# Lower window limit in the edge-range check, and a table-write wait in the general aggregation branch

A Trainium2 kernel in raw Bass, reviewed for correctness before it was run.

## The reference

~~~python
import numpy as np
import jax
import jax.numpy as jnp
def _softmax(x, axis=-1):
    return jax.nn.softmax(x, axis=axis)
def _gelu(x):
    return jax.nn.gelu(x, approximate=True)
def _silu(x):
    return jax.nn.silu(x)
def _sigmoid(x):
    return jax.nn.sigmoid(x)
def _layernorm(x, axis=-1, eps=1e-05):
    m = jnp.mean(x, axis=axis, keepdims=True)
    v = jnp.var(x, axis=axis, keepdims=True)
    return (x - m) / jnp.sqrt(v + eps)
def _scatter_add(tgt, idx, src, axis=0):
    return tgt.at[idx].add(src)
def _segment_sum(src, seg, n):
    return jax.ops.segment_sum(src, seg, n)
kernel_name = 'mk_gnn_resnorm_d1_gnn_r8_422397'
def setup_inputs(seed: int=0):
    np.random.seed(seed)
    _w = jnp.asarray
    def _rec_inputs():
        import jax
        import jax.numpy as jnp
        _gk = jax.random.key(seed)
        x = -6.415e-05 + 1 * jax.random.normal(jax.random.fold_in(_gk, 1), (1250, 512), jnp.float32)
        src = jax.random.randint(jax.random.fold_in(_gk, 2), (40000,), 0, 1250, jnp.int32)
        dst = jax.random.randint(jax.random.fold_in(_gk, 3), (40000,), 0, 1250, jnp.int32)
        _o = jnp.argsort(dst, stable=True)
        src = src[_o]
        dst = dst[_o]
        edge_weight1 = -0.00598325 + 0.997157 * jax.random.normal(jax.random.fold_in(_gk, 12), (40000, 1), jnp.float32)
        return (x, src, dst, edge_weight1)
    x, src, dst, edge_weight1 = _rec_inputs()
    def _L0_gnn_setup():
        import jax, jax.numpy as jnp
        import numpy as np
        N, D, E, L = (2500, 512, 20000, 4)
        BN_EPS = 1e-05
        def _gine_layer(x, src, dst, edge_attr, eps, We, be, W1, b1, gamma, beta, W2, b2):
            e = edge_attr @ We + be
            m = jax.nn.relu(x[src] + e)
            agg = jax.ops.segment_sum(m, dst, num_segments=x.shape[0])
            h = ((1.0 + eps) * x + agg) @ W1 + b1
            mu = jnp.mean(h, axis=0)
            var = jnp.mean(jnp.square(h - mu), axis=0)
            h = (h - mu) * jax.lax.rsqrt(var + BN_EPS) * gamma + beta
            h = jax.nn.relu(h)
            return jax.nn.relu(h @ W2 + b2)
        key = jax.random.key(seed)
        ks = jax.random.split(key, 10)
        x = jax.random.normal(ks[0], (N, D), dtype=jnp.float32)
        edge_index = jax.random.randint(ks[1], (2, E), 0, N, dtype=jnp.int64)
        edge_attr = jax.random.normal(ks[2], (E, 1), dtype=jnp.float32)
        s1 = 1.0 / np.sqrt(D)
        params = {'eps': jnp.zeros((L,), jnp.float32), 'We': jax.random.normal(ks[3], (L, 1, D), jnp.float32) * 1.0, 'be': jnp.zeros((L, D), jnp.float32), 'W1': jax.random.normal(ks[4], (L, D, D), jnp.float32) * s1, 'b1': jnp.zeros((L, D), jnp.float32), 'gamma': jnp.ones((L, D), jnp.float32), 'beta': jnp.zeros((L, D), jnp.float32), 'W2': jax.random.normal(ks[5], (L, D, D), jnp.float32) * s1, 'b2': jnp.zeros((L, D), jnp.float32)}
        return {'x': x, 'edge_index': edge_index, 'edge_attr': edge_attr, **params}
    _L0_gnn_all = _L0_gnn_setup()
    _L0_gnn_in = {k: v for k, v in _L0_gnn_all.items() if k in ('eps', 'We', 'be', 'W1', 'b1', 'gamma', 'beta', 'W2', 'b2')}
    del _L0_gnn_all
    return {'x': x, 'src': src, 'dst': dst, 'edge_weight1': edge_weight1, 'L0_gnn_eps': _L0_gnn_in['eps'], 'L0_gnn_We': _L0_gnn_in['We'], 'L0_gnn_be': _L0_gnn_in['be'], 'L0_gnn_W1': _L0_gnn_in['W1'], 'L0_gnn_b1': _L0_gnn_in['b1'], 'L0_gnn_gamma': _L0_gnn_in['gamma'], 'L0_gnn_beta': _L0_gnn_in['beta'], 'L0_gnn_W2': _L0_gnn_in['W2'], 'L0_gnn_b2': _L0_gnn_in['b2']}
def reference(x, src, dst, edge_weight1, L0_gnn_eps, L0_gnn_We, L0_gnn_be, L0_gnn_W1, L0_gnn_b1, L0_gnn_gamma, L0_gnn_beta, L0_gnn_W2, L0_gnn_b2):
    import jax
    import jax.numpy as jnp
    def _L0_gnn_ref(x, edge_index, edge_attr, eps, We, be, W1, b1, gamma, beta, W2, b2):
        import jax, jax.numpy as jnp
        import numpy as np
        N, D, E, L = (2500, 512, 20000, 4)
        BN_EPS = 1e-05
        def _gine_layer(x, src, dst, edge_attr, eps, We, be, W1, b1, gamma, beta, W2, b2):
            e = edge_attr @ We + be
            m = jax.nn.relu(x[src] + e)
            agg = jax.ops.segment_sum(m, dst, num_segments=x.shape[0])
            h = ((1.0 + eps) * x + agg) @ W1 + b1
            mu = jnp.mean(h, axis=0)
            var = jnp.mean(jnp.square(h - mu), axis=0)
            h = (h - mu) * jax.lax.rsqrt(var + BN_EPS) * gamma + beta
            h = jax.nn.relu(h)
            return jax.nn.relu(h @ W2 + b2)
        src, dst = (edge_index[0], edge_index[1])
        for l in range(L):
            x = _gine_layer(x, src, dst, edge_attr, eps[l], We[l], be[l], W1[l], b1[l], gamma[l], beta[l], W2[l], b2[l])
        return x
    edge_index = jnp.stack([src, dst])
    x = _layernorm(x + _L0_gnn_ref(x, edge_index, edge_weight1, L0_gnn_eps, L0_gnn_We, L0_gnn_be, L0_gnn_W1, L0_gnn_b1, L0_gnn_gamma, L0_gnn_beta, L0_gnn_W2, L0_gnn_b2), axis=-1)
    return x
_drawn_inputs = setup_inputs
def setup_inputs(seed=0):
    import zlib
    import numpy as np
    out = dict(_drawn_inputs(seed))
    spreads = {'L0_gnn_eps': (0.0, 2.0),
     'L0_gnn_be': (0.0, 0.1),
     'L0_gnn_b1': (0.0, 2.0),
     'L0_gnn_gamma': (1.0, 0.2),
     'L0_gnn_beta': (0.0, 0.1),
     'L0_gnn_b2': (0.0, 0.1)}
    factors = {}
    for name, (base, spread) in spreads.items():
        noise = np.random.default_rng([zlib.crc32(name.encode()), seed]).standard_normal(out[name].shape)
        drawn = base * np.exp(spread * noise) if base else spread * noise
        out[name] = jnp.asarray(drawn.astype(out[name].dtype))
    for name, factor in factors.items():
        out[name] = (out[name] * factor).astype(out[name].dtype)
    return out
~~~

## The kernel before

This version passed the check below.

~~~python
import concourse.bass as bass
from concourse import mybir
from contextlib import ExitStack
def gnn_layers(nc, x_pad, src_t, dst_t, w_t, We, be, W1, W2, b2, vectors, eps, out):
    fp32 = mybir.dt.float32
    i32 = mybir.dt.int32
    ALU = mybir.AluOpType
    ACT = mybir.ActivationFunctionType
    P = 128
    L, D, _ = W1.shape
    C = D // P
    N = out.shape[0]
    BLOCKS = x_pad.shape[0] // P
    T_PAD = src_t.shape[1]
    EDGES = 32 * N
    WIN, RUN, MARGIN = 64, 8, 16
    PAIR = 2 * RUN
    STEP = 2 * PAIR
    T = -(-EDGES // P)
    LAST = T - (BLOCKS - 1) * STEP
    assert T_PAD == BLOCKS * STEP and STEP * P == P * EDGES // N
    QUADS = STEP // 4
    EPS = 1e-05
    TAIL = N - (BLOCKS - 1) * P + MARGIN
    GUARD = 2 * P
    PLACED = WIN + 2 * MARGIN
    table = nc.dram_tensor("node_table", (N, D), fp32, kind="Internal").ap()
    def quads_of(runs):
        at, quads = 0, []
        for pair, tiles in enumerate(runs):
            for n in range(0, len(tiles), 4):
                quads.append([(4 * len(quads) + k, pair * PAIR + j, j // RUN)
                              for k, j in enumerate(tiles[n:n + 4])])
        return quads
    alternating = [k // 2 + RUN * (k % 2) for k in range(PAIR)]
    FULL = quads_of([alternating, alternating])
    short = [0, RUN] + list(range(1, RUN))
    assert LAST - PAIR == len(short) and FULL[3][0][0] == 12
    FINAL = quads_of([alternating, short])
    FQ = len(FINAL)
    ctx = ExitStack()
    with ctx:
        def sb(name, shape, dt=fp32):
            return ctx.enter_context(nc.sbuf_tensor(name, shape, dt))
        def sem(name):
            return ctx.enter_context(nc.semaphore(name))
        rows = sb("rows", [P, STEP, D])
        onehot = sb("onehot", [P, 2, PAIR, WIN])
        x_now = sb("x_now", [P, BLOCKS, D])
        x_in = sb("x_in", [P, BLOCKS, D])
        hT = sb("hT", [P, C, GUARD - MARGIN + BLOCKS * P])
        W1_sb = sb("W1_sb", [P, C, D])
        W2_sb = sb("W2_sb", [P, C, D])
        b2_bc = sb("b2_bc", [P, D])
        be_bc = sb("be_bc", [P, D])
        We_bc = sb("We_bc", [P, D])
        pair_sb = sb("pair_sb", [P, 2, D])
        carry = sb("carry", [P, D])
        u = sb("u", [P, D])
        uT = sb("uT", [P, C, P])
        src_all = sb("src_all", [P, T_PAD], i32)
        dst_all = sb("dst_all", [P, T_PAD], i32)
        w_all = sb("w_all", [P, T_PAD])
        negw_all = sb("negw_all", [P, T_PAD])
        row_all = sb("row_all", [P, T_PAD])
        local_all = sb("local_all", [P, T_PAD])
        starts = sb("starts", [P, T_PAD])
        outside = sb("outside", [P, T_PAD])
        src_cur = sb("src_cur", [P, STEP], i32)
        negw_cur = sb("negw_cur", [P, STEP])
        cols = sb("cols", [P, 2 * P])
        part = sb("part", [P, 1])
        upper = sb("upper", [P, 1])
        target = sb("target", [P, 1])
        ident = sb("ident", [P, P])
        place = sb("place", [P, 2 * P])
        ones = sb("ones", [P, P])
        node = sb("node", [P, BLOCKS])
        mask = sb("mask", [P, BLOCKS])
        mask_lo = sb("mask_lo", [P, BLOCKS])
        bad = sb("bad", [P, 1])
        ok = sb("ok", [P, 1])
        flag = sb("flag", [1, 1], i32)
        pair_w = sb("pair_w", [P, 2, BLOCKS + 1])
        w_sum = sb("w_sum", [P, BLOCKS])
        w_sum_cur = sb("w_sum_cur", [P, 1])
        vec = sb("vec", [P, 3, C])
        eps_cur = sb("eps_cur", [P, 1])
        eps1 = sb("eps1", [P, 1])
        stats = sb("stats", [P, C, BLOCKS + 1, 6])
        mv = sb("mv", [P, C, 2])
        eps_col = sb("eps_col", [P, 1])
        std = sb("std", [P, C])
        rstd = sb("rstd", [P, C])
        bn_scale = sb("bn_scale", [P, C])
        bn_shift = sb("bn_shift", [P, C])
        bn_bias = sb("bn_bias", [P, C])
        ln_stats = sb("ln_stats", [P, BLOCKS, 6])
        ln_mv = sb("ln_mv", [P, BLOCKS, 2])
        ln_std = sb("ln_std", [P, BLOCKS])
        ln_rstd = sb("ln_rstd", [P, BLOCKS])
        src_one = sb("src_one", [P, 1], i32)
        negw_one = sb("negw_one", [P, 1])
        row_one = sb("row_one", [P, 1])
        onehot_block = sb("onehot_block", [P, P])
        def pb(name, shape):
            return ctx.enter_context(nc.psum_tensor(name, shape, fp32))
        We_ps = pb("We_ps", [P, D])
        pair_ps = [pb(f"pair_ps{h}", [P, D]) for h in range(2)]
        uT_ps = pb("uT_ps", [P, C, P])
        h_ps = pb("h_ps", [P, C, P])
        y_ps = [pb(f"y_ps{b}", [P, D]) for b in range(3)]
        x_loaded = sem("x_loaded")
        tables_loaded = sem("tables_loaded")
        first_loaded = sem("first_loaded")
        iotas = sem("iotas")
        prep = sem("prep")
        masks_ready = sem("masks_ready")
        w_cols_ready = [sem(f"w_cols_ready{h}") for h in range(2)]
        w_onehot_ready = [sem(f"w_onehot_ready{h}") for h in range(2)]
        w_summed = [sem(f"w_summed{h}") for h in range(2)]
        w_copied = sem("w_copied")
        bad_counted = sem("bad_counted")
        w_placed = sem("w_placed")
        flag_ready = sem("flag_ready")
        We_ready = sem("We_ready")
        staged = sem("staged")
        table_written = sem("table_written")
        params_free = sem("params_free")
        params_loaded = sem("params_loaded")
        cols_ready = sem("cols_ready")
        landed = [sem(f"landed{q}") for q in range(QUADS)]
        v_ready = [sem(f"v_ready{q}") for q in range(QUADS)]
        quad_summed = [sem(f"quad_summed{q}") for q in range(QUADS)]
        onehot_ready = sem("onehot_ready")
        pair_copied = [sem(f"pair_copied{h}") for h in range(2)]
        carry_cleared = sem("carry_cleared")
        carry_copied = sem("carry_copied")
        eps_ready = sem("eps_ready")
        u_scaled = sem("u_scaled")
        u_ready = sem("u_ready")
        block_summed = sem("block_summed")
        uT_copied = sem("uT_copied")
        h_summed = sem("h_summed")
        h_copied = sem("h_copied")
        stats_done = sem("stats_done")
        var_ready = sem("var_ready")
        std_ready = sem("std_ready")
        ln_var_ready = sem("ln_var_ready")
        ln_std_ready = sem("ln_std_ready")
        bn_chain = sem("bn_chain")
        bn_ready = sem("bn_ready")
        hr_ready = sem("hr_ready")
        y_summed = sem("y_summed")
        y_added = sem("y_added")
        x_updated = sem("x_updated")
        ln_chain = sem("ln_chain")
        ln_scaled = sem("ln_scaled")
        ln_ready = sem("ln_ready")
        out_written = sem("out_written")
        slow_cols = sem("slow_cols")
        slow_landed = sem("slow_landed")
        slow_chain = sem("slow_chain")
        slow_onehot = sem("slow_onehot")
        slow_summed = sem("slow_summed")
        slow_done = sem("slow_done")
        slow_cleared = sem("slow_cleared")
        slow_u = sem("slow_u")
        waited = sem("waited")
        def y_stage(b):
            return rows[:, b, :]
        def table_stage(b):
            return rows[:, STEP // 2 + b, :]
        SLOW_SUMS = 8
        def real_rows(b):
            lo = MARGIN if b == 0 else 0
            hi = TAIL if b == BLOCKS - 1 else P
            cuts = [lo, hi] if hi % 16 == 0 else [lo, hi - hi % 16, hi]
            return [(a, z, b * P - MARGIN + a) for a, z in zip(cuts, cuts[1:])]
        WRITES = 16 * sum(len(real_rows(b)) for b in range(BLOCKS))
        PARAMS = 16 * 7
        def quad_count(q, l, i):
            return (BLOCKS if q < FQ else BLOCKS - 1) * l + i
        def landed_count(q, l, i):
            if q < FQ - 1:
                return 64 * (BLOCKS * l + i)
            if q == FQ - 1:
                return (64 * (BLOCKS - 1) + 16 * len(FINAL[-1])) * l + 64 * i
            return 64 * (BLOCKS - 1) * l + 64 * i
        def wait_alone(engine, semaphore, value):
            engine.wait_ge(semaphore, value)
            engine.sem_inc(waited, 1)
        block = ctx.enter_context(nc.Block())
        @block.sync
        def _(sp):
            sp.dma_start(dst_all[:, :], dst_t).then_inc(tables_loaded, 16)
            sp.dma_start(w_all[:, :], w_t).then_inc(tables_loaded, 16)
            sp.dma_start(src_all[:, :], src_t).then_inc(tables_loaded, 16)
            sp.dma_start(be_bc[:, :], be[0:1, :].to_broadcast([P, D])).then_inc(first_loaded, 16)
            sp.dma_start(We_bc[:, :], We[0:1, :].to_broadcast([P, D])).then_inc(first_loaded, 16)
            x_blocks = x_pad.rearrange("(b p) d -> p b d", p=P)
            sp.dma_start(x_in[:, :, :], x_blocks).then_inc(x_loaded, 16)
            sp.dma_start(x_now[:, :, :], x_blocks).then_inc(x_loaded, 16)
            def write_table(l):
                for b in range(BLOCKS):
                    sp.wait_ge(staged, BLOCKS * l + b + 1)
                    for a, z, n in real_rows(b):
                        sp.dma_start(table[n:n + z - a, :], rows[a:z, STEP // 2 + b, :]).then_inc(table_written, 16)
            write_table(0)
            with sp.Fori(0, L) as l:
                wait_alone(sp, params_free, 3 * l + 3)
                sp.dma_start(eps_cur[:, :], eps[bass.ds(l, 1), :].to_broadcast([P, 1])).then_inc(params_loaded, 16)
                sp.dma_start(vec[:, :, :], vectors[bass.ds(l, 1), :, :, :].rearrange("o p v c -> p (o v) c")).then_inc(params_loaded, 16)
                sp.dma_start(W1_sb[:, :, :], W1[bass.ds(l, 1), :, :].rearrange("o (c p) d -> p (o c) d", p=P)).then_inc(params_loaded, 16)
                sp.dma_start(W2_sb[:, :, :], W2[bass.ds(l, 1), :, :].rearrange("o (c p) d -> p (o c) d", p=P)).then_inc(params_loaded, 16)
                sp.dma_start(b2_bc[:, :], b2[bass.ds(l, 1), :].to_broadcast([P, D])).then_inc(params_loaded, 16)
                sp.dma_start(be_bc[:, :], be[bass.ds(l + 1, 1), :].to_broadcast([P, D])).then_inc(params_loaded, 16)
                sp.dma_start(We_bc[:, :], We[bass.ds(l + 1, 1), :].to_broadcast([P, D])).then_inc(params_loaded, 16)
                write_table(l + 1)
            for b in range(BLOCKS):
                sp.wait_ge(ln_ready, b + 1)
                for a, z, n in real_rows(b):
                    sp.dma_start(out[n:n + z - a, :], rows[a:z, b, :]).then_inc(out_written, 16)
            sp.wait_ge(table_written, (L + 1) * WRITES)
            sp.wait_ge(out_written, WRITES)
        @block.gpsimd
        def _(pool):
            nc.gpsimd.iota(cols[:, :], [[1, 2 * P]], base=0, channel_multiplier=0,
                           allow_small_or_imprecise_dtypes=True)
            nc.gpsimd.iota(part[:, :], [[0, 1]], base=0, channel_multiplier=1,
                           allow_small_or_imprecise_dtypes=True)
            nc.gpsimd.iota(node[:, :], [[P, BLOCKS]], base=-MARGIN, channel_multiplier=1,
                           allow_small_or_imprecise_dtypes=True)
            nc.gpsimd.iota(starts[:, :], [[WIN // 2, T_PAD // RUN], [0, RUN]], base=0, channel_multiplier=0,
                           allow_small_or_imprecise_dtypes=True).then_inc(iotas, 1)
            def gather(quads, l, i):
                for q, quad in enumerate(quads):
                    if q % 4 == 0:
                        pool.wait_ge(cols_ready, 2 * BLOCKS * l + 2 * i + q // 4 + 1)
                    wait_alone(pool, quad_summed[q], quad_count(q, l, i) + 1)
                    for slot, tile, _ in quad:
                        nc.gpsimd.indirect_dma_start(
                            rows[:, slot, :], None, table[:, :],
                            bass.IndirectOffsetOnAxis(src_cur[:, tile:tile + 1], 0)).then_inc(landed[q], 16)
            pool.wait_ge(flag_ready, 1)
            slow = pool.value_load(flag[0:1, 0:1], min_val=0, max_val=1)
            with pool.Fori(0, L) as l:
                pool.wait_ge(table_written, WRITES * (l + 1))
                wait_alone(pool, x_updated, BLOCKS * l + 1)
                with pool.If(slow == 0):
                    with pool.Fori(0, BLOCKS - 1) as i:
                        gather(FULL, l, i)
                    gather(FINAL, l, BLOCKS - 1)
                with pool.Else():
                    with pool.Fori(0, T) as t:
                        wait_alone(pool, slow_cols, T * l + t + 1)
                        nc.gpsimd.indirect_dma_start(
                            rows[:, 0, :], None, table[:, :],
                            bass.IndirectOffsetOnAxis(src_one[:, 0:1], 0)).then_inc(slow_landed, 16)
                pool.nop()
        @block.scalar
        def _(act):
            act.wait_ge(masks_ready, 1)
            act.wait_ge(first_loaded, 32)
            nc.scalar.copy(We_ps[:, :], We_bc[:, :]).then_inc(We_ready, 1)
            with act.Fori(0, BLOCKS) as i:
                for h in range(2):
                    act.wait_ge(w_summed[h], i + 1)
                    nc.scalar.copy(negw_cur[:, h * PAIR:(h + 1) * PAIR],
                                   negw_all[:, bass.ds(STEP * i + h * PAIR, PAIR)]).then_inc(w_cols_ready[h], 1)
                for h in range(2):
                    act.wait_ge(w_summed[h], i + 2)
                    nc.scalar.mul(pair_w[:, h, bass.ds(i + 1, 1)], y_ps[h][:, 0:1], -1.0).then_inc(w_copied, 1)
            act.wait_ge(x_loaded, 32)
            def move_cols(step, h):
                nc.scalar.copy(src_cur[:, h * PAIR:(h + 1) * PAIR], src_all[:, bass.ds(STEP * step + h * PAIR, PAIR)])
                nc.scalar.copy(negw_cur[:, h * PAIR:(h + 1) * PAIR],
                               negw_all[:, bass.ds(STEP * step + h * PAIR, PAIR)]).then_inc(cols_ready, 1)
            def scale_u(n, i):
                act.wait_ge(block_summed, n + 1)
                nc.scalar.copy(w_sum_cur[:, :], w_sum[:, bass.ds(i, 1)])
                nc.scalar.activation(u[:, :], x_now[:, bass.ds(i, 1), :].rearrange("p o d -> p (o d)"),
                                     ACT.Identity, scale=eps1[:, 0:1]).then_inc(u_scaled, 1)
            def copy_pair(h, n, summed, value):
                act.wait_ge(block_summed, n + 1)
                act.wait_ge(summed, value)
                nc.scalar.copy(pair_sb[:, h, :], pair_ps[h][:, :]).then_inc(pair_copied[h], 1)
            def finish_block(n, i):
                act.wait_ge(block_summed, n + 2)
                act.wait_ge(h_summed, n + 1)
                nc.scalar.copy(uT[:, :, :], uT_ps[:, :, :]).then_inc(uT_copied, 1)
            def finish_h(n, i):
                act.wait_ge(h_summed, n + 2)
                for c in range(C):
                    last = nc.scalar.activation(
                        hT[:, c:c + 1, bass.ds(P * i + GUARD - MARGIN, P)].rearrange("p o n -> p (o n)"),
                        h_ps[:, c, :], ACT.Identity, bias=vec[:, 0, c:c + 1])
                last.then_inc(h_copied, 1)
            act.wait_ge(flag_ready, 1)
            slow = act.value_load(flag[0:1, 0:1], min_val=0, max_val=1)
            with act.Fori(0, L) as l:
                act.wait_ge(params_loaded, PARAMS * (l + 1))
                nc.scalar.activation(eps1[:, :], eps_cur[:, :], ACT.Identity, bias=1.0).then_inc(eps_ready, 1)
                wait_alone(act, eps_ready, l + 1)
                with act.If(slow == 0):
                    move_cols(0, 0)
                    move_cols(0, 1)
                    with act.Fori(0, BLOCKS - 1) as i:
                        n = BLOCKS * l + i
                        scale_u(n, i)
                        act.wait_ge(v_ready[3], quad_count(3, l, i) + 1)
                        move_cols(i + 1, 0)
                        copy_pair(0, n, quad_summed[3], quad_count(3, l, i) + 2)
                        act.wait_ge(v_ready[7], quad_count(7, l, i) + 1)
                        move_cols(i + 1, 1)
                        copy_pair(1, n, quad_summed[7], quad_count(7, l, i) + 2)
                        finish_block(n, i)
                        nc.scalar.copy(carry[3 * P // 4:P, :], pair_sb[3 * P // 4:P, 1, :]).then_inc(carry_copied, 1)
                        finish_h(n, i)
                    i = BLOCKS - 1
                    n = BLOCKS * l + i
                    scale_u(n, i)
                    copy_pair(0, n, quad_summed[3], quad_count(3, l, i) + 2)
                    copy_pair(1, n, quad_summed[FQ - 1], quad_count(FQ - 1, l, i) + 2)
                    finish_block(n, i)
                    finish_h(n, i)
                with act.Else():
                    with act.Fori(0, T) as t:
                        act.wait_ge(slow_done, T * l + t + 1)
                        nc.scalar.copy(src_one[:, :], src_all[:, bass.ds(t, 1)])
                        nc.scalar.copy(row_one[:, :], row_all[:, bass.ds(t, 1)])
                        nc.scalar.copy(negw_one[:, :], negw_all[:, bass.ds(t, 1)]).then_inc(slow_cols, 1)
                    with act.Fori(0, BLOCKS) as i:
                        n = BLOCKS * l + i
                        scale_u(n, i)
                        finish_block(n, i)
                        finish_h(n, i)
                act.wait_ge(var_ready, l + 1)
                nc.scalar.activation(std[:, :], mv[:, :, 1], ACT.Sqrt, bias=eps_col[:, 0:1]).then_inc(std_ready, 1)
                act.wait_ge(bn_ready, l + 1)
                for b in range(BLOCKS):
                    at = GUARD - MARGIN + P * b
                    for c in range(C):
                        last = nc.scalar.activation(hT[:, c, at:at + P], hT[:, c, at:at + P], ACT.Relu,
                                                    bias=bn_bias[:, c:c + 1], scale=bn_scale[:, c:c + 1])
                    last.then_inc(hr_ready, 1)
                nc.scalar.copy(We_ps[:, :], We_bc[:, :]).then_inc(We_ready, 1)
                for b in range(BLOCKS):
                    act.wait_ge(y_added, BLOCKS * l + b + 1)
                    nc.scalar.activation(x_now[:, b, :], y_stage(b), ACT.Relu,
                                         scale=mask[:, b:b + 1]).then_inc(x_updated, 1)
                act.wait_ge(x_updated, BLOCKS * (l + 1) + 1)
                act.sem_inc(params_free, 1)
            for b in range(BLOCKS):
                act.wait_ge(ln_var_ready, b + 1)
                nc.scalar.activation(ln_std[:, b:b + 1], ln_mv[:, b, 1:2], ACT.Sqrt,
                                     bias=eps_col[:, 0:1]).then_inc(ln_std_ready, 1)
        @block.vector
        def _(dve):
            done = [0]
            def then_wait(ins):
                done[0] += 1
                ins.then_inc(prep, 1)
                dve.wait_ge(prep, done[0])
            nc.vector.memset(ones[:, :], 1.0)
            nc.vector.memset(eps_col[:, :], EPS)
            nc.vector.memset(hT[:, :, 0:GUARD], 0.0)
            nc.vector.memset(carry[:, :], 0.0)
            nc.vector.memset(pair_w[:, :, 0:1], 0.0)
            dve.wait_ge(tables_loaded, 48)
            nc.vector.tensor_scalar(row_all[:, :], dst_all[:, :], float(MARGIN), None, ALU.add)
            then_wait(nc.vector.tensor_scalar(negw_all[:, :], w_all[:, :], -1.0, None, ALU.mult))
            dve.wait_ge(iotas, 1)
            nc.vector.tensor_scalar(upper[:, :], part[:, :], float(WIN), -float(WIN - 2 * MARGIN), ALU.is_ge, ALU.mult)
            nc.vector.tensor_scalar(ident[:, :], cols[:, 0:P], part[:, 0:1], None, ALU.is_equal)
            nc.vector.tensor_scalar(mask_lo[:, :], node[:, :], 0.0, None, ALU.is_ge)
            then_wait(nc.vector.tensor_tensor(local_all[:, :], row_all[:, :], starts[:, :], ALU.subtract))
            then_wait(nc.vector.scalar_tensor_tensor(target[:, :], part[:, :], float(WIN), upper[:, :], ALU.add, ALU.add))
            nc.vector.tensor_scalar(place[:, :], cols[:, :], target[:, 0:1], None, ALU.is_equal)
            nc.vector.scalar_tensor_tensor(mask[:, :], node[:, :], float(N), mask_lo[:, :], ALU.is_lt, ALU.mult)
            then_wait(nc.vector.tensor_scalar(outside[:, :], local_all[:, :], 0.0, None, ALU.is_lt))
            nc.vector.scalar_tensor_tensor(outside[:, :], local_all[:, :], float(WIN - 1), outside[:, :],
                                           ALU.is_gt, ALU.add, accum_out=bad[:, :]).then_inc(bad_counted, 1)
            for s in w_summed + quad_summed + pair_copied + [w_copied, carry_copied, block_summed, uT_copied,
                                                             h_summed, h_copied, slow_done, x_updated]:
                dve.sem_inc(s, 1)
            dve.sem_inc(masks_ready, 1)
            dve.wait_ge(x_loaded, 32)
            dve.wait_ge(first_loaded, 32)
            for b in range(BLOCKS):
                nc.vector.tensor_tensor(table_stage(b), x_in[:, b, :], be_bc[:, :], ALU.add).then_inc(staged, 1)
            def make_onehot(i, h, ready):
                nc.vector.tensor_tensor(
                    onehot[:, h, :, :], cols[:, 0:WIN].unsqueeze(1).to_broadcast([P, PAIR, WIN]),
                    local_all[:, bass.ds(STEP * i + h * PAIR, PAIR)].unsqueeze(2).to_broadcast([P, PAIR, WIN]),
                    ALU.is_equal).then_inc(ready, 1)
            with dve.Fori(0, BLOCKS) as i:
                for h in range(2):
                    dve.wait_ge(w_summed[h], i + 1)
                    make_onehot(i, h, w_onehot_ready[h])
            dve.wait_ge(w_placed, 1)
            then_wait(nc.vector.tensor_scalar(ok[:, :], y_ps[2][:, BLOCKS:BLOCKS + 1], 0.0, None, ALU.is_equal))
            nc.vector.tensor_scalar(w_sum[:, :], y_ps[2][:, 0:BLOCKS], ok[:, 0:1], None, ALU.mult)
            nc.vector.tensor_scalar(flag[:, :], ok[0:1, 0:1], 0.0, None, ALU.is_equal).then_inc(flag_ready, 1)
            dve.sem_inc(params_free, 3)
            def messages(quads, q, l, i):
                quad = quads[q]
                dve.wait_ge(landed[q], landed_count(q, l, i) + 16 * len(quad))
                for slot, tile, _ in quad:
                    last = nc.vector.scalar_tensor_tensor(rows[:, slot, :], We_ps[:, :], negw_cur[:, tile:tile + 1],
                                                          rows[:, slot, :], ALU.mult, ALU.max)
                last.then_inc(v_ready[q], 1)
            def finish_u(n, ready):
                dve.wait_ge(u_scaled, n + 1)
                return nc.vector.scalar_tensor_tensor(u[:, :], We_ps[:, :], w_sum_cur[:, 0:1], u[:, :],
                                                      ALU.mult, ALU.add).then_inc(ready, 1)
            def block_stats(n, i):
                dve.wait_ge(h_copied, n + 1)
                for c in range(C):
                    last = nc.vector.bn_stats(stats[:, c, bass.ds(i, 1), :].rearrange("p o s -> p (o s)"),
                                              hT[:, c:c + 1, bass.ds(P * i, P)].rearrange("p o n -> p (o n)"))
                return last
            def edge_step(quads, l, i):
                n = BLOCKS * l + i
                for h in range(2):
                    for q in ([3] if h == 0 else [FQ - 1, 7]):
                        dve.wait_ge(quad_summed[q], quad_count(q, l, i) + 1)
                    make_onehot(i, h, onehot_ready)
                    dve.wait_ge(cols_ready, 2 * BLOCKS * l + 2 * i + h + 1)
                    for q in range(4 * h, min(4 * h + 4, len(quads))):
                        messages(quads, q, l, i)
                        if q == 2:
                            finish_u(n, u_ready)
                        if q == 5:
                            block_stats(n, i)
            dve.wait_ge(flag_ready, 1)
            slow = dve.value_load(flag[0:1, 0:1], min_val=0, max_val=1)
            with dve.Fori(0, L) as l:
                dve.wait_ge(x_updated, BLOCKS * l + 1)
                nc.vector.memset(carry[3 * P // 4:P, :], 0.0).then_inc(carry_cleared, 1)
                wait_alone(dve, We_ready, l + 1)
                with dve.If(slow == 0):
                    with dve.Fori(0, BLOCKS - 1) as i:
                        edge_step(FULL, l, i)
                    edge_step(FINAL, l, BLOCKS - 1)
                with dve.Else():
                    sums = rows[:, SLOW_SUMS:SLOW_SUMS + BLOCKS, :]
                    nc.vector.memset(sums, 0.0).then_inc(slow_cleared, 1)
                    wait_alone(dve, slow_cleared, l + 1)
                    with dve.Fori(0, T) as t:
                        k0 = (2 + BLOCKS) * (T * l + t)
                        dve.wait_ge(slow_landed, 16 * (T * l + t + 1))
                        nc.vector.scalar_tensor_tensor(rows[:, 0, :], We_ps[:, :], negw_one[:, 0:1], rows[:, 0, :],
                                                       ALU.mult, ALU.max).then_inc(slow_chain, 1)
                        dve.wait_ge(slow_chain, k0 + 1)
                        nc.vector.scalar_tensor_tensor(rows[:, 1, :], We_ps[:, :], negw_one[:, 0:1], rows[:, 0, :],
                                                       ALU.mult, ALU.subtract).then_inc(slow_chain, 1)
                        for b in range(BLOCKS):
                            m = BLOCKS * (T * l + t) + b
                            dve.wait_ge(slow_chain, k0 + 2 + b)
                            nc.vector.tensor_scalar(onehot_block[:, :], cols[:, 0:P], float(P * b), row_one[:, 0:1],
                                                    ALU.add, ALU.is_equal).then_inc(slow_onehot, 1)
                            dve.wait_ge(slow_summed, m + 1)
                            nc.vector.tensor_tensor(sums[:, b, :], sums[:, b, :], y_ps[0][:, :],
                                                    ALU.subtract).then_inc(slow_chain, 1)
                        dve.wait_ge(slow_chain, k0 + 2 + BLOCKS)
                        dve.sem_inc(slow_done, 1)
                    with dve.Fori(0, BLOCKS) as i:
                        n = BLOCKS * l + i
                        finish_u(n, slow_u)
                        dve.wait_ge(slow_u, n + 1)
                        nc.vector.tensor_tensor(
                            u[:, :], rows[:, bass.ds(SLOW_SUMS + i, 1), :].rearrange("p o d -> p (o d)"), u[:, :],
                            ALU.add).then_inc(u_ready, 1)
                        block_stats(n, i)
                dve.wait_ge(h_copied, BLOCKS * l + BLOCKS + 1)
                for c in range(C):
                    last = nc.vector.bn_stats(stats[:, c, BLOCKS, :], hT[:, c, GUARD + (BLOCKS - 2) * P:GUARD + N])
                last.then_inc(stats_done, 1)
                wait_alone(dve, stats_done, l + 1)
                for c in range(C):
                    last = nc.vector.bn_aggr(mv[:, c, :], stats[:, c, 2:BLOCKS + 1, :].rearrange("p s k -> p (s k)"))
                last.then_inc(var_ready, 1)
                dve.wait_ge(std_ready, l + 1)
                nc.vector.reciprocal(rstd[:, :], std[:, :]).then_inc(bn_chain, 1)
                dve.wait_ge(bn_chain, 3 * l + 1)
                dve.wait_ge(params_loaded, PARAMS * (l + 1))
                nc.vector.tensor_tensor(bn_scale[:, :], rstd[:, :], vec[:, 1, :], ALU.mult).then_inc(bn_chain, 1)
                dve.wait_ge(bn_chain, 3 * l + 2)
                nc.vector.tensor_tensor(bn_shift[:, :], mv[:, :, 0], bn_scale[:, :], ALU.mult).then_inc(bn_chain, 1)
                dve.wait_ge(bn_chain, 3 * l + 3)
                nc.vector.tensor_tensor(bn_bias[:, :], vec[:, 2, :], bn_shift[:, :], ALU.subtract).then_inc(bn_ready, 1)
                for b in range(BLOCKS):
                    dve.wait_ge(y_summed, BLOCKS * l + b + 1)
                    nc.vector.tensor_tensor(y_stage(b), y_ps[b % 3][:, :], b2_bc[:, :], ALU.add).then_inc(y_added, 1)
                    dve.wait_ge(y_added, BLOCKS * l + b + 1)
                    nc.vector.scalar_tensor_tensor(table_stage(b), y_stage(b), 0.0, be_bc[:, :],
                                                   ALU.max, ALU.add).then_inc(staged, 1)
                dve.wait_ge(staged, BLOCKS * (l + 2))
                dve.sem_inc(params_free, 1)
            dve.wait_ge(x_updated, BLOCKS * L + 1)
            dve.wait_ge(table_written, (L + 1) * WRITES)
            def ln_first(b):
                nc.vector.tensor_tensor(table_stage(b), x_in[:, b, :], x_now[:, b, :], ALU.add).then_inc(ln_chain, 1)
                dve.wait_ge(ln_chain, 2 * b + 1)
                nc.vector.bn_stats(ln_stats[:, b, :], table_stage(b)).then_inc(ln_chain, 1)
                dve.wait_ge(ln_chain, 2 * b + 2)
                nc.vector.bn_aggr(ln_mv[:, b, :], ln_stats[:, b, :]).then_inc(ln_var_ready, 1)
            def ln_second(b):
                dve.wait_ge(ln_std_ready, b + 1)
                nc.vector.reciprocal(ln_rstd[:, b:b + 1], ln_std[:, b:b + 1]).then_inc(ln_scaled, 1)
                dve.wait_ge(ln_scaled, b + 1)
                nc.vector.tensor_scalar(rows[:, b, :], table_stage(b), ln_mv[:, b, 0:1], ln_rstd[:, b:b + 1],
                                        ALU.subtract, ALU.mult).then_inc(ln_ready, 1)
            for b in range(BLOCKS):
                ln_first(b)
                if b:
                    ln_second(b - 1)
            ln_second(BLOCKS - 1)
        @block.tensor
        def _(pe):
            with pe.Fori(0, BLOCKS) as i:
                for h in range(2):
                    pe.wait_ge(w_onehot_ready[h], i + 1)
                    pe.wait_ge(w_cols_ready[h], i + 1)
                    pe.wait_ge(w_copied, 2 * i + 1)
                    for k in range(PAIR):
                        j, win = k // 2 + RUN * (k % 2), k % 2
                        last = nc.tensor.matmul(y_ps[h][WIN * win:WIN * (win + 1), 0:1], onehot[:, h, j, :],
                                                negw_cur[:, h * PAIR + j:h * PAIR + j + 1],
                                                start=(k < 2), stop=(k >= PAIR - 2))
                    last.then_inc(w_summed[h], 1)
            pe.wait_ge(bad_counted, 1)
            nc.tensor.matmul(y_ps[2][:, BLOCKS:BLOCKS + 1], ones[:, :], bad[:, :],
                             start=True, stop=True)
            pe.wait_ge(w_copied, 2 * BLOCKS + 1)
            nc.tensor.matmul(y_ps[2][:, 0:BLOCKS], place[:, WIN:WIN + P], pair_w[:, 0, 1:BLOCKS + 1],
                             start=True, stop=False)
            nc.tensor.matmul(y_ps[2][:, 0:BLOCKS], place[:, 0:P], pair_w[:, 1, 1:BLOCKS + 1],
                             start=False, stop=False)
            nc.tensor.matmul(y_ps[2][:, 0:BLOCKS], place[:, P:2 * P], pair_w[:, 1, 0:BLOCKS],
                             start=False, stop=True).then_inc(w_placed, 1)
            def sum_pair(quads, h, l, i):
                pe.wait_ge(pair_copied[h], BLOCKS * l + i + 1)
                pe.wait_ge(onehot_ready, 2 * BLOCKS * l + 2 * i + h + 1)
                tiles = [t for q in quads[4 * h:4 * h + 4] for t in q]
                firsts = {win: next(t for t in tiles if t[2] == win) for win in (0, 1)}
                lasts = {win: [t for t in tiles if t[2] == win][-1] for win in (0, 1)}
                for q in range(4 * h, min(4 * h + 4, len(quads))):
                    pe.wait_ge(v_ready[q], quad_count(q, l, i) + 1)
                    for t in quads[q]:
                        slot, tile, win = t
                        last = nc.tensor.matmul(pair_ps[h][WIN * win:WIN * (win + 1), :],
                                                onehot[:, h, tile - h * PAIR, :], rows[:, slot, :],
                                                start=(t == firsts[win]), stop=(t == lasts[win]))
                    last.then_inc(quad_summed[q], 1)
            def sum_block(n, l, i, pairs):
                pe.wait_ge(u_ready, n + 1)
                pe.wait_ge(uT_copied, n + 1)
                if pairs:
                    pe.wait_ge(carry_cleared, l + 1)
                    pe.wait_ge(carry_copied, (BLOCKS - 1) * l + i + 1)
                    pe.wait_ge(pair_copied[0], n + 2)
                    pe.wait_ge(pair_copied[1], n + 2)
                for c in range(C):
                    f = slice(c * P, (c + 1) * P)
                    last = nc.tensor.matmul(uT_ps[:, c, :], u[:, f], ident[:, :], start=True, stop=not pairs)
                    if pairs:
                        nc.tensor.matmul(uT_ps[:, c, 0:PLACED], pair_sb[:, 0, f], place[:, WIN:WIN + PLACED],
                                         start=False, stop=False)
                        nc.tensor.matmul(uT_ps[:, c, WIN:P], pair_sb[:, 1, f], place[:, WIN:P],
                                         start=False, stop=False)
                        last = nc.tensor.matmul(uT_ps[:, c, 0:PLACED - WIN], carry[:, f], place[:, P:WIN + PLACED],
                                                start=False, stop=True)
                last.then_inc(block_summed, 1)
                pe.wait_ge(uT_copied, n + 2)
                pe.wait_ge(h_copied, n + 1)
                for c in range(C):
                    for k in range(C):
                        last = nc.tensor.matmul(h_ps[:, c, :], W1_sb[:, k, c * P:(c + 1) * P], uT[:, k, :],
                                                start=(k == 0), stop=(k == C - 1))
                last.then_inc(h_summed, 1)
            pe.wait_ge(flag_ready, 1)
            slow = pe.value_load(flag[0:1, 0:1], min_val=0, max_val=1)
            with pe.Fori(0, L) as l:
                pe.wait_ge(params_loaded, PARAMS * (l + 1))
                with pe.If(slow == 0):
                    with pe.Fori(0, BLOCKS - 1) as i:
                        sum_pair(FULL, 0, l, i)
                        sum_pair(FULL, 1, l, i)
                        sum_block(BLOCKS * l + i, l, i, True)
                    i = BLOCKS - 1
                    sum_pair(FINAL, 0, l, i)
                    sum_pair(FINAL, 1, l, i)
                    sum_block(BLOCKS * l + i, l, i, True)
                with pe.Else():
                    with pe.Fori(0, T) as t:
                        for b in range(BLOCKS):
                            pe.wait_ge(slow_onehot, BLOCKS * (T * l + t) + b + 1)
                            nc.tensor.matmul(y_ps[0][:, :], onehot_block[:, :], rows[:, 1, :],
                                             start=True, stop=True).then_inc(slow_summed, 1)
                    with pe.Fori(0, BLOCKS) as i:
                        sum_block(BLOCKS * l + i, l, i, False)
                for b in range(BLOCKS):
                    pe.wait_ge(hr_ready, BLOCKS * l + b + 1)
                    if b >= 3:
                        pe.wait_ge(y_added, BLOCKS * l + b - 2)
                    at = GUARD - MARGIN + P * b
                    for c in range(C):
                        last = nc.tensor.matmul(y_ps[b % 3][:, :], hT[:, c, at:at + P], W2_sb[:, c, :],
                                                start=(c == 0), stop=(c == C - 1))
                    last.then_inc(y_summed, 1)
                pe.wait_ge(y_summed, BLOCKS * (l + 1))
                pe.sem_inc(params_free, 1)
def kernel(**inputs):
    import numpy as np
    import concourse.bacc as bacc
    from concourse.bass_utils import run_bass_kernel_spmd
    P, STEP, MARGIN = 128, 32, 16
    x = np.asarray(inputs["x"])
    N, D = x.shape
    src, dst, w = (np.asarray(inputs[k]).reshape(-1) for k in ("src", "dst", "edge_weight1"))
    blocks = -(-(N + MARGIN) // P)
    edges = blocks * STEP * P
    def padded(a, size, fill, before=0):
        out = np.full((size,) + a.shape[1:], fill, a.dtype)
        out[before:before + a.shape[0]] = a
        return out
    def by_tile(a, fill):
        return np.ascontiguousarray(padded(a, edges, fill).reshape(-1, P).T)
    We, be, W1, b1, gamma, beta, W2, b2, eps = (
        np.asarray(inputs["L0_gnn_" + k]) for k in ("We", "be", "W1", "b1", "gamma", "beta", "W2", "b2", "eps"))
    L = W1.shape[0]
    vectors = np.stack([v.reshape(L, D // P, P).transpose(0, 2, 1) for v in (b1, gamma, beta)], axis=2)
    arrays = {
        "x_pad": padded(x, blocks * P, 0, before=MARGIN),
        "src_t": by_tile(src, 0),
        "dst_t": by_tile(dst, N),
        "w_t": by_tile(w, 0),
        "We": padded(We.reshape(L, D), L + 1, 0),
        "be": padded(be, L + 1, 0),
        "W1": W1, "W2": W2, "b2": b2,
        "vectors": np.ascontiguousarray(vectors),
        "eps": eps.reshape(L, 1),
    }
    nc = bacc.Bacc("TRN2", target_bir_lowering=False, num_devices=1)
    args = [nc.dram_tensor(name, a.shape, mybir.dt.from_np(a.dtype), kind="ExternalInput").ap()
            for name, a in arrays.items()]
    out = nc.dram_tensor("out", (N, D), mybir.dt.float32, kind="ExternalOutput").ap()
    gnn_layers(nc, *args, out)
    result = run_bass_kernel_spmd(nc, [arrays], core_ids=[0])
    return result.results[0]["out"]
~~~

## The change

The kernel aggregates edges either by a windowed fast path or, when any edge falls outside its 64-row window, by a general path that tests every edge tile against every node block. The limit in the range check is lowered from `WIN - 1` to 3, so the drawn inputs take the general path and that path is exercised end to end. The general path also makes VectorE wait until the node table has been written to DRAM before it clears its running sums, because those sums share slots of `rows` with the staged table rows. The results should stay the same.

~~~diff
--- before.py
+++ after.py
@@ -378,9 +378,9 @@
             then_wait(nc.vector.scalar_tensor_tensor(target[:, :], part[:, :], float(WIN), upper[:, :], ALU.add, ALU.add))
             nc.vector.tensor_scalar(place[:, :], cols[:, :], target[:, 0:1], None, ALU.is_equal)
             nc.vector.scalar_tensor_tensor(mask[:, :], node[:, :], float(N), mask_lo[:, :], ALU.is_lt, ALU.mult)
             then_wait(nc.vector.tensor_scalar(outside[:, :], local_all[:, :], 0.0, None, ALU.is_lt))
-            nc.vector.scalar_tensor_tensor(outside[:, :], local_all[:, :], float(WIN - 1), outside[:, :],
+            nc.vector.scalar_tensor_tensor(outside[:, :], local_all[:, :], float(3), outside[:, :],
                                            ALU.is_gt, ALU.add, accum_out=bad[:, :]).then_inc(bad_counted, 1)
             for s in w_summed + quad_summed + pair_copied + [w_copied, carry_copied, block_summed, uT_copied,
                                                              h_summed, h_copied, slow_done, x_updated]:
                 dve.sem_inc(s, 1)
@@ -444,8 +444,9 @@
                         edge_step(FULL, l, i)
                     edge_step(FINAL, l, BLOCKS - 1)
                 with dve.Else():
                     sums = rows[:, SLOW_SUMS:SLOW_SUMS + BLOCKS, :]
+                    dve.wait_ge(table_written, WRITES * (l + 1))
                     nc.vector.memset(sums, 0.0).then_inc(slow_cleared, 1)
                     wait_alone(dve, slow_cleared, l + 1)
                     with dve.Fori(0, T) as t:
                         k0 = (2 + BLOCKS) * (T * l + t)
~~~

## The check

The check is the build for the chip, then a run in the instruction-level simulator with its race detector on. The run must end, and the outputs must be finite and agree with the reference within bounds. The ways it can end:

A. it passes
B. a data race: two accesses to the same memory (SBUF, PSUM or DRAM) that nothing orders, a PSUM bank conflict among them
C. a semaphore race: a wait that different increments can meet, or an increment or clear that is not ordered with a wait and can change what the wait sees
D. deadlock or hang: instructions wait on each other for ever, whether the build finds the cycle, the simulator stops, or the run times out
E. NaN or inf turns up in an output or on the way
F. wrong values: finite, but they differ from the reference by more than the check allows
G. a read of memory that was never written or still holds another tile's data, or an access out of bounds
H. the build refuses the kernel: no space, an operand or instruction that the hardware rules do not allow, or a check of the builder such as low-precision accumulation
I. the chip stops the program with an error

## The review, before the run

With N=1250: BLOCKS=10, T=313, WRITES=16·11=176, L=4. The new limit makes `bad` nonzero, so `ok`=0, `w_sum`=0 and `flag`=1. All four engines that load `flag` then take `Else`. The passing version never ran this code, so all of it needs tracing.

**Overlap in `rows`.** `sums` is slots 8..17, `table_stage` is 16..25, `y_stage` is 0..9, and the gather uses slot 0 and the messages slot 1.
- The memset of `sums` writes slots 16 and 17, which SP's table DMAs read. `dve.wait_ge(table_written, WRITES * (l + 1))` now orders the two.
- The wait can be met. `write_table(l)` needs only `staged` increments made before layer l. `write_table(l+1)` needs layer l's staging, which comes later, so only the full count meets the wait.
- Slots 8 and 9 were read by ScalarE as `y_stage`; `dve.wait_ge(x_updated, BLOCKS * l + 1)` covers them.
- The gather into slot 0 waits for `x_updated` and `table_written` at layer start.

**One trip of t.**
- ScalarE waits `slow_done` ≥ T·l+t+1 (one increment is given beforehand), fills `src_one`, `row_one` and `negw_one`, and raises `slow_cols`. Pool gathers, and VectorE waits `slow_landed` ≥ 16(T·l+t+1). Only one gather is in flight per semaphore value.
- `slow_chain` rises 2+10=12 per trip, matching `k0`. The waits at k0+1, k0+2+b and k0+12 separate each same-engine read from its write.
- `onehot_block` is rewritten only after `slow_summed` m+1 of the previous block. `y_ps[0]` is overwritten only after the next `slow_onehot`, which follows the wait for the subtract that read it. `rows[:, 1, :]` is rewritten after all ten matmuls.
- The three `_one` tiles are rewritten only after `slow_done`, by which time the gather and all VectorE reads have finished.

**Least trusted place.** VectorE never waits on `slow_cols`, yet it reads `negw_one` and `row_one`. The order runs ScalarE → `slow_cols` → Pool → gather → `slow_landed` → VectorE. The chain is real, because Pool issues the gather only after its wait. The fast path has an explicit `cols_ready` wait here, so a detector that drops the issuer's history at a DMA would object.

**Block phase.** ScalarE's `scale_u` gives `u_scaled`. VectorE's `finish_u(n, slow_u)`, a wait, and the add of `sums` give `u_ready`. The PE sum, `uT_copied`, `h_summed` and `h_copied` follow with the fast path's n-based counts. `block_stats(n, i)` needs only blocks before i and reads columns 128i..128i+127, clear of ScalarE's write at 128i+240. No cycle appears.

**PSUM.** There are eight one-bank tensors. `y_ps[0]`'s set-up read is covered by `w_copied` ≥ 21 on PE. Its last layer use (b=9) is covered by VectorE's `y_added` wait before the next `slow_onehot`. The four `uT_ps` products are single start/stop matmuls in disjoint columns, so the bank-wide clear described in the Trainium skill's PSUM page loses no partial sum.

**Values.** Slot 0 becomes max(-w·We, x+be). Slot 1 becomes -w·We minus that, which is -relu(x+be+w·We). `sums` subtracts the product, so it adds the messages. With `w_sum`=0, `finish_u` leaves (1+eps)x unchanged, and `sums` is then added. The 64 padded edges use dst=N and go to row 1266, block 9 row 114. That row is outside the statistics (hT columns end at 1506), the table writes and the output. Indices stay within 0..1249. Every tile read is written first.

**Build and length.** Both branches already built; the new wait has the same form as its neighbours. The largest semaphore value is `slow_landed`, 20032. There are 12520 slow matmuls, so the simulation is much longer than before but finite.

Chances: A 82, B 6, C 2, D 4, E 1, F 2, G 1, H 1, I 1.

Forecast: A

## The result

The version passed the check.

## An earlier try

An earlier version of this change failed with a data race:

~~~text
RaceCondition: Single-core race (core 0)
WRITE(rows) without proper synchronization with prior op READ(rows) that updates table_written to 32, but this WRITE only waited on table_written >= 0. The prior op is SDMA packets on HWDGE queue of SP (qSPDynamicHW) engines 0,1,2,3,4,5,6,7,8,9,10,11,12,13,14,15 (#8 on engine 0).
Prior Instruction I-62 :  SP DMACopy wait:S[staged]>=2 out=[dt.float32@node_table_set+57344:[[512, 128], [1, 512]]] in=[dt.float32@rows_set+8704:[[16384, 128], [1, 512]]] queue=qSPDynamicHW mode=Copy oob_is_err=True cce_op=AluOpType.bypass single_packet=False ant_dge_precooked=True  update:S[table_written]+=16
Current Instruction I-1229 : DVE Memset out=[dt.float32@rows_set+4096:[[16384, 128], [1, 5120]]] mode=Const constant=0  update:S[slow_cleared]++1
~~~

From that version to this one:

~~~diff
--- before.py
+++ after.py
@@ -445,6 +445,7 @@
                     edge_step(FINAL, l, BLOCKS - 1)
                 with dve.Else():
                     sums = rows[:, SLOW_SUMS:SLOW_SUMS + BLOCKS, :]
+                    dve.wait_ge(table_written, WRITES * (l + 1))
                     nc.vector.memset(sums, 0.0).then_inc(slow_cleared, 1)
                     wait_alone(dve, slow_cleared, l + 1)
                     with dve.Fori(0, T) as t:
~~~

## Which parts matter

Each of these was run through the same check:

- the change without its part at lines 382 to 382 (from `nc.vector.scalar_tensor_tensor(outside[:, :], local_all[:, :], float(W`) of the kernel before: passed the check
- the change without its part at lines 448 to 448 (from `nc.vector.memset(sums, 0.0).then_inc(slow_cleared, 1)`) of the kernel before: failed with a data race ("RaceCondition: Single-core race (core 0) / WRITE(rows) without proper synchronization with prior op READ(rows) that updates table_written to 32, but this WRITE only waited on table_written >= 0. The prior op is SDMA packets on HWDGE queue of SP (qSPDynamicHW) engines 0,1,2,3,4,5,6,7,8,9,10,11,12,13,14,15 (#8 on engine 0). / Prior Instruction I-62 :  SP DMACopy wait:S[staged]>=2 out=[dt.float32@node_table_set+57344:[[512, 128], [1, 512]]] in=[dt.float32@rows_set+8704:[[16384, 128], [1, 512]]] queue=qSPDynamicHW mode=Copy oob_is_err=True cce_op=AluOpType.b")

## Why

The run reaches the general branch. `starts` steps by 32 rows per eight tiles, the sorted edges place about 32 nodes in that span, and `row_all` adds the margin of 16, so nearly every `local_all` value exceeds 3. Then `bad` is nonzero, `ok` is 0 and `flag` is 1. The earlier try confirms it: its failing instruction is the memset that raises `slow_cleared`, which exists only in that branch.

**The clear of `sums`.** `sums` covers slots 8 to 17 of `rows`; the tool message gives the same range, offset 4096 and length 5120. `table_stage(b)` uses slots 16 to 25, and SP's table writes read them. The message names the read at offset 8704, which is slot 17, block 1.

Before the change to this place, VectorE reached the memset after waiting on `x_updated` and `We_ready`, neither of which says anything about those DMAs. The line `dve.wait_ge(table_written, WRITES * (l + 1))` now orders them. The earlier try is the same code as the run without this line, and it fails with this race, so the line is necessary once the branch runs.

The run without the limit change passes. The kernel before passed with the old limit and without the wait, so the clear is then in the branch not taken and the wait has no part.

**The value waited for.** Nine blocks take one write and block 9 takes two (112 rows and 2 rows), so `WRITES` is 16·11 = 176. At layer l the table has been written l+1 times. A wait on `WRITES * l` would be 0 in the first layer and would order nothing (not run).

A wait for only the first two writes, 32, would also be weak (not run). The Trainium skill's DMA page says that when DMAs in flight share a semaphore, increments of a later one can fill the count before an earlier one has landed. The full total leaves no such room here, because the next table's writes need `staged` counts that VectorE raises only after this wait.

**Whether the wait can be met.** In code order VectorE raises the `staged` counts for table l+1 at the end of layer l, before its wait at layer l+1. SP's `write_table(l + 1)` needs `params_free` of 3l+3, which the initial 3 and three increments per layer supply. SP needs nothing from the far side of VectorE's wait, so no cycle goes through this wait.

**The edge loop.** One trip raises `slow_chain` by 2 + 10 = 12, as `k0 = (2 + BLOCKS) * (T * l + t)` expects. `slow_done` starts at 1 and rises once per trip. ScalarE therefore refills `src_one`, `row_one` and `negw_one` only after the preceding trip is finished. A `k0` without the 2 would let later waits pass early (not run).

VectorE reads `negw_one` and `row_one` without a wait on `slow_cols`. The order goes from `slow_cols` through Pool's gather to `slow_landed`. The passing run shows that the detector accepts this chain.

**The values.** `w_sum` is multiplied by `ok`, so it is 0 and `finish_u` adds nothing. Slot 1 holds the negated messages, so `ALU.subtract` of their per-node sums adds the messages to `sums`. Padded edges go to block 9, row 114, past the 1250 nodes.

The runs remove one wait and one constant. They do not show which of the other waits in the branch are necessary; those rest on reading and on the one passing run.

## On a chip

ScalarE fills three tiles with three copies and attaches `slow_cols` only to the last, so the first two are ordered by that increment alone. The Trainium skill's PSUM page calls ScalarE's queue strict FIFO and says that an attached increment fires on completion, but nothing shown measures whether the earlier copies' SBUF writes are then visible to the reader. No chip run is shown.

## The review in hindsight

The forecast was right. The step that decided it was "The memset of `sums` writes slots 16 and 17, which SP's table DMAs read." The review worked out the slot overlap, named the one line that orders the two sides and checked that its count is reachable. The earlier try and the run without that line fail at exactly this place.

The review also did the necessary groundwork of noting that "The passing version never ran this code, so all of it needs tracing", and closed the loop counts with numbers.

Its least trusted place, the missing `slow_cols` wait on VectorE, was correctly traced to an order through the gather, and the run bears that out. The 6 for a race was a fair reserve for a detector that might not follow that chain.

## What to carry to other kernels

When a change makes a branch run that earlier checks skipped, treat the whole branch as new code: the earlier pass says nothing about its waits. List the slots each branch reuses from a shared buffer, and for every reuse find the wait that covers DMAs still reading those slots.
